# A change to a kernel

A Trainium2 kernel in raw Bass. Each change is traced through the code before it is run; then its result is given, and at the end why.

## The inputs

The reference program's inputs, by name, type and shape:

~~~text
x: float32 [3125, 128]
src: int32 [103125]
dst: int32 [103125]
edge_attr_64: float32 [103125, 64]
edge_type_64: int32 [103125]
edge_weight1: float32 [103125, 1]
node_vec1: float32 [3125, 1]
L0_gnn_query_embedding: float32 [1, 128]
L0_gnn_relation_embeddings: float32 [64, 128]
L0_gnn_Wq: float32 [256, 128]
L0_gnn_bq: float32 [128]
L0_gnn_Wk: float32 [256, 128]
L0_gnn_bk: float32 [128]
L0_gnn_Wv: float32 [128, 128]
L0_gnn_bv: float32 [128]
L0_gnn_Wo: float32 [128, 128]
L0_gnn_bo: float32 [128]
L1_gnn_W1: float32 [128, 128]
L1_gnn_a_src1: float32 [8, 16]
L1_gnn_a_dst1: float32 [8, 16]
L1_gnn_b1: float32 [128]
L1_gnn_W2: float32 [128, 128]
L1_gnn_a_src2: float32 [8, 16]
L1_gnn_a_dst2: float32 [8, 16]
L1_gnn_b2: float32 [128]
L2_gnn_Wq: float32 [128, 128]
L2_gnn_bq: float32 [128]
L2_gnn_Wk: float32 [128, 128]
L2_gnn_bk: float32 [128]
L2_gnn_Wv: float32 [128, 128]
L2_gnn_bv: float32 [128]
L2_gnn_We: float32 [64, 8]
L2_gnn_be: float32 [8]
L2_gnn_Wc1: float32 [1, 32]
L2_gnn_bc1: float32 [32]
L2_gnn_Wc2: float32 [32, 8]
L2_gnn_bc2: float32 [8]
L2_gnn_Wd1: float32 [1, 16]
L2_gnn_bd1: float32 [16]
L2_gnn_Wd2: float32 [16, 8]
L2_gnn_bd2: float32 [8]
L2_gnn_Wo: float32 [128, 128]
L2_gnn_bo: float32 [128]
L2_gnn_gamma: float32 [128]
L2_gnn_beta: float32 [128]
~~~

## The kernel

This version passes the check below. Parts that the changes do not touch are left out, as marked.

~~~python
from contextlib import ExitStack, contextmanager
import concourse.bass as bass
from concourse import mybir
ALU = mybir.AluOpType
ACT = mybir.ActivationFunctionType
AX = mybir.AxisListType
F32 = mybir.dt.float32
BF16 = mybir.dt.bfloat16
F16 = mybir.dt.float16
I32 = mybir.dt.int32
U32 = mybir.dt.uint32
P = 128
# ... lines 13 to 20 left out
EPS = 1e-5
# ... lines 22 to 29 left out
BANKC = 3
class Chain:
    def __init__(self, semaphore):
        self.semaphore, self.count = semaphore, 0
    def one(self):
        self.count += 1
        return 1
    def clear(self):
        count, self.count = self.count, 0
        return count
def heads(ap):
    return ap.rearrange("p (h d) -> p h d", h=HEADS)
def program(nc, a, out):
    N, D = a["x"].shape
    E = a["src"].shape[0]
    NB = -(-N // P)
    NPAD = NB * P
# ... lines 47 to 49 left out
    HD = D // HEADS
# ... lines 51 to 59 left out
    RMAX = (E + E // P) // RUN + 2 * NB
# ... lines 61 to 66 left out
    SCALE = 1.0 / HD ** 0.5
# ... lines 68 to 82 left out
    with ExitStack() as ctx:
        def sb(name, shape, dt=F32):
            return ctx.enter_context(nc.sbuf_tensor(name, shape, dt))
        made = {}
        scopes = [(ctx, made)]
        def s(name):
            for _, names in scopes:
                if name in names:
                    return names[name]
            owner, names = scopes[-1]
            names[name] = owner.enter_context(nc.semaphore(name))
            return names[name]
# ... lines 95 to 118 left out
        table = [dram(f"table{n}", [NPAD, w]) for n, w in enumerate([W0, W1, W1, W1, D, D])]
        ident = sb("ident", [P, P])
        ones = sb("ones", [P, P])
        zerob = sb("zerob", [P, P], BF16)
        zero_i = sb("zero_i", [RUN, REC], I32)
        before = sb("before", [P, P])
# ... lines 125 to 140 left out
        w_l2 = sb("w_l2", [P, 3 * D])
        b_l2 = sb("b_l2", [P, 3 * D])
# ... lines 143 to 155 left out
        xs = sb("xs", [P, NB, D])
# ... lines 157 to 175 left out
        rstd = sb("rstd", [P, 1])
        newt = sb("newt", [P, 1])
        hid = sb("hid", [P, D])
        hid_t = sb("hid_t", [P, D])
        den = sb("den", [P, HEADS])
        top = sb("top", [P, HEADS])
# ... lines 182 to 188 stand in the diff
        stage_i = sb("stage_i", [P, 1], I32)
        ss = sb("ss", [P, SLOTS + 1, HEADS])
        bank = [ctx.enter_context(nc.psum_tensor(f"bank{n}", [P, 512], F32)) for n in range(8)]
        ps_t, ps_p, ps_rel = bank[0][:, 0:P], bank[0][:, P:], bank[2:4]
        ps_got, ps_w = [bank[1], bank[5], bank[6]], bank[7]
        of_features = ExitStack()
        def fb(name, shape, dt=F32):
            return of_features.enter_context(nc.sbuf_tensor(name, shape, dt))
        dist = fb("dist", [EP, EC])
        with semaphores_of_a_stage(), ExitStack() as early:
            def eb(name, shape, dt=F32):
                return early.enter_context(nc.sbuf_tensor(name, shape, dt))
# ... lines 201 to 237 left out
            with nc.Block() as block:
# ... lines 239 to 307 left out
                def _(pool):
# ... lines 309 to 313 left out
                    pool.memset(wd2[:], 0.0).then_inc(ch.semaphore, ch.one())
                    pool.memset(wc2[:], 0.0).then_inc(ch.semaphore, ch.one())
                    pool.memset(ones[:], 1.0).then_inc(ch.semaphore, ch.one())
# ... lines 317 to 322 stand in the diff
                    pool.memset(ss[:], 1.0).then_inc(ch.semaphore, ch.one())
                    pool.wait_ge(ch.semaphore, ch.count)
                    pool.sem_inc(s("cleared"), 1)
                    pool.affine_select(out=ident[:], in_=ones[:], pattern=[[-1, P]], compare_op=ALU.is_equal,
# ... lines 327 to 337 left out
                    pool.sem_inc(ch.semaphore, -ch.clear())
# ... lines 339 to 344 left out
                def _(dve):
# ... lines 346 to 431 left out
                    with dve.Fori(0, DVE_RANKS) as b:
                        dve.tensor_scalar(greater[:], keyall[:], key[:, bass.ds(b, 1)], 0.0, ALU.is_gt, ALU.add,
                                          accum_out=rank[:, bass.ds(b, 1)]).then_inc(s("ranked"), 1)
# ... lines 435 to 543 left out
                def _(act):
# ... lines 545 to 548 left out
                    act.sem_inc(s("act_chain"), -1)
                    with act.Fori(DVE_RANKS, NB) as b:
                        act.activation(signs[:], keyall[:], ACT.Sign, bias=neg_key[:, bass.ds(b, 1)],
                                       accum_out=rank[:, bass.ds(b, 1)]).then_inc(s("act_chain"), 1)
                        act.wait_ge(s("act_chain"), 1)
                        act.sem_inc(s("act_chain"), -1)
# ... lines 555 to 559 left out
                    act.sem_inc(s("act_chain"), -1)
# ... lines 561 to 782 left out
            act.sem_inc(s("act_chain"), -1)
# ... lines 784 to 806 left out
            act.sem_inc(s("act_chain"), -1)
            act.dma_start(fts_d[:, bass.ds(t * CB, CB)], fts[k][:]).then_inc(s(f"fts_free{k}"), 16)
        with semaphores_of_a_stage(), ExitStack() as mid:
            def eb(name, shape, dt=F32):
                return mid.enter_context(nc.sbuf_tensor(name, shape, dt))
# ... lines 812 to 855 left out
            with nc.Block() as block:
                @block.gpsimd
                def _(pool):
                    total = runs_in_all(pool)
# ... lines 860 to 872 left out
                def _(dve):
# ... lines 874 to 917 left out
                    total = runs_in_all(dve)
                    with dve.Fori(0, total) as r:
# ... lines 920 to 952 left out
                        for k in range(RUN // 8):
                            dve.max(chosen[:, 40 + 8 * k:48 + 8 * k], keys[now][:]).then_inc(ch.semaphore, ch.one())
                            dve.wait_ge(ch.semaphore, ch.count)
                            if k < RUN // 8 - 1:
                                to = 3 - now
# ... lines 958 to 1016 left out
                def _(act):
# ... lines 1018 to 1023 left out
                        act.sem_inc(s("act_chain"), -1)
# ... lines 1025 to 1028 left out
                    def step(k, t, ahead=True, load=True):
                        if ahead:
                            act_copy_turned(act, 1 - k)
                        if load:
                            act_attr_load(act, 1 - k, t + 3)
                        act_store_features(act, k, t)
# ... lines 1035 to 1049 left out
                def _(pe):
# ... lines 1051 to 1058 left out
                    def step(k, ahead=True):
                        if ahead:
                            pe_turn_edges(pe, 1 - k)
                        pe_features(pe, k)
# ... lines 1063 to 1106 left out
        def edge_buffers(scope, n):
            def bb(name, shape, dt=F32):
                return scope.enter_context(nc.sbuf_tensor(f"{name}_{n}", shape, dt))
# ... lines 1110 to 1150 left out
        def dve_rsqrt(dve, ch, v, to, t, one_column=True):
            dve.tensor_scalar(to.bitcast(I32), v.bitcast(I32), -0.5, RSQRT_SEED, ALU.mult, ALU.add).then_inc(ch.semaphore, ch.one())
            dve.tensor_scalar(v, v, -0.5, None, ALU.mult).then_inc(ch.semaphore, ch.one())
            dve.wait_ge(ch.semaphore, ch.count)
            for _ in range(3):
                if one_column:
                    dve.tensor_scalar(t, to, to, v, ALU.mult, ALU.mult).then_inc(ch.semaphore, ch.one())
                    dve.wait_ge(ch.semaphore, ch.count)
                else:
                    dve.tensor_tensor(t, to, to, ALU.mult).then_inc(ch.semaphore, ch.one())
# ... lines 1161 to 1163 left out
                dve.scalar_tensor_tensor(to, t, 1.5, to, ALU.add, ALU.mult).then_inc(ch.semaphore, ch.one())
                dve.wait_ge(ch.semaphore, ch.count)
        def dve_centre(dve, ch, x):
            dve.bn_stats(st6[:], x).then_inc(ch.semaphore, ch.one())
            dve.wait_ge(ch.semaphore, ch.count)
            dve.bn_aggr(mv[:], st6[:]).then_inc(ch.semaphore, ch.one())
            dve.wait_ge(ch.semaphore, ch.count)
            dve.tensor_scalar(var[:], mv[:, 1:2], EPS, None, ALU.add).then_inc(ch.semaphore, ch.one())
            dve.tensor_scalar(hid[:], x, mv[:, 0:1], 0.0, ALU.subtract, ALU.max).then_inc(ch.semaphore, ch.one())
            dve.wait_ge(ch.semaphore, ch.count)
        def dve_seed(dve, ch):
            dve.tensor_scalar(rstd[:].bitcast(I32), var[:].bitcast(I32), -0.5, RSQRT_SEED, ALU.mult, ALU.add).then_inc(ch.semaphore, ch.one())
# ... lines 1176 to 1178 left out
        def dve_newton(dve, ch, steps):
            for _ in range(steps):
                dve.tensor_scalar(newt[:], rstd[:], rstd[:], var[:], ALU.mult, ALU.mult).then_inc(ch.semaphore, ch.one())
# ... lines 1182 to 1194 stand in the diff
            if normalise:
                dve_seed(dve, ch)
            dve.wait_ge(s("hid_turned"), 1)
            dve.sem_inc(s("hid_turned"), -1)
            dve.tensor_copy(hid_t[:], ps_t[:, 0:P]).then_inc(ch.semaphore, ch.one())
            dve.wait_ge(ch.semaphore, ch.count)
            dve.sem_inc(s("hid_t_ready"), 1)
            if normalise:
                dve_newton(dve, ch, 2)
            if meanwhile:
                meanwhile()
            dve.wait_ge(s("projected"), 1)
            dve.sem_inc(s("projected"), -1)
        def dve_table(dve, ch, b, number):
            order = perm if number == 6 else permr
            dve.tensor_copy(stage_i[:], order[:, bass.ds(b, 1)]).then_inc(ch.semaphore, ch.one())
            dve.wait_ge(ch.semaphore, ch.count)
            dve.sem_inc(s("table_ready"), 1)
        def blk(t, b, c0, c1):
            return t[:, bass.ds(b, 1), c0:c1].rearrange("p o c -> p (o c)")
        def dve_to_l0(dve, ch, b, wait, padding=False):
            dve.tensor_scalar(hid[:], blk(xs, b, 0, D), mvs[:, bass.ds(b, 1), 0], rstds[:, bass.ds(b, 1)], ALU.subtract, ALU.mult).then_inc(ch.semaphore, ch.one())
            dve.wait_ge(ch.semaphore, ch.count)
            dve.tensor_scalar(hid[:], hid[:], 0.0, None, ALU.max).then_inc(ch.semaphore, ch.one())
            dve.wait_ge(ch.semaphore, ch.count)
            dve_project(dve, ch)
            wait()
            dve.tensor_tensor(stage0[:, 0:D], ps_p[:, 0:D], b_l0[:, 0:D], ALU.add).then_inc(ch.semaphore, ch.one())
            dve.tensor_tensor(stage0[:, D:].rearrange("p (h v) -> p h v", h=HEADS)[:, :, 0:HD],
                              heads(ps_p[:, D:2 * D]), heads(b_l0[:, D:2 * D]), ALU.add).then_inc(ch.semaphore, ch.one())
            dve.tensor_copy(stage_i[:], permr[:, bass.ds(b, 1)]).then_inc(ch.semaphore, ch.one())
# ... lines 1226 to 1229 left out
            dve.sem_inc(s("table_ready"), 1)
            dve.tensor_tensor(blk(own0, b, 0, D), ps_p[:, 2 * D:3 * D], b_l0[:, 2 * D:], ALU.add).then_inc(ch.semaphore, ch.one())
# ... lines 1232 to 1234 left out
        def dve_to_conv(dve, ch, b, wait, number, meanwhile=None, normalise=False):
# ... lines 1236 to 1243 left out
            dve.tensor_scalar(stage1[:, D:W1], blk(own1, b, D, W1), padneg[:, bass.ds(b, 1)], None, ALU.add).then_inc(ch.semaphore, ch.one())
            dve.tensor_copy(stage1[:, 0:D], blk(own1, b, 0, D)).then_inc(ch.semaphore, ch.one())
            dve_table(dve, ch, b, number)
        def dve_softmax_mean(dve, ch, state, eps, to):
# ... lines 1248 to 1252 left out
            dve.tensor_tensor(heads(to), by_head[:, :, 0:HD], den[:].unsqueeze(2).broadcast_to([P, HEADS, HD]), ALU.mult).then_inc(ch.semaphore, ch.one())
            dve.wait_ge(ch.semaphore, ch.count)
        def after_l0(dve, ch, b, wait, meanwhile):
            dve_softmax_mean(dve, ch, work[:, SLOTS, 0:HV], 1e-8, hid[:])
            def prepare():
                dve.tensor_tensor(tmp[:], blk(xs, b, 0, D), bo0[:], ALU.add).then_inc(ch.semaphore, ch.one())
                dve.wait_ge(ch.semaphore, ch.count)
                if meanwhile:
                    meanwhile()
            dve_project(dve, ch, prepare)
            dve.tensor_tensor(blk(xs, b, 0, D), ps_p[:, 0:D], tmp[:], ALU.add).then_inc(ch.semaphore, ch.one())
            dve.wait_ge(ch.semaphore, ch.count)
            dve_centre(dve, ch, blk(xs, b, 0, D))
            dve_to_conv(dve, ch, b, wait, 1, normalise=True)
        def after_conv(n):
            def run(dve, ch, b, wait, meanwhile):
                dve.tensor_scalar(den[:], den[:], 1e-16, None, ALU.add).then_inc(ch.semaphore, ch.one())
                dve.wait_ge(ch.semaphore, ch.count)
                dve.reciprocal(den[:], den[:]).then_inc(ch.semaphore, ch.one())
                dve.wait_ge(ch.semaphore, ch.count)
                dve.tensor_tensor(heads(tmp[:]), heads(sum_c[:]), den[:].unsqueeze(2).broadcast_to([P, HEADS, HD]), ALU.mult).then_inc(ch.semaphore, ch.one())
                dve.wait_ge(ch.semaphore, ch.count)
                if n < 2:
                    dve.wait_ge(s("hid_free"), 1)
                    dve.sem_inc(s("hid_free"), -1)
                    dve.tensor_tensor(hid[:], tmp[:], b_g[min(n, 1)][:], ALU.add).then_inc(ch.semaphore, ch.one())
                    dve.wait_ge(ch.semaphore, ch.count)
                    dve.sem_inc(s("hid_ready"), 1)
# ... lines 1281 to 1304 stand in the diff
                act.wait_ge(s("act_chain"), 1)
                act.sem_inc(s("act_chain"), -1)
            act.wait_ge(s("hid_turned"), 1)
            act.sem_inc(s("hid_turned"), -1)
            act.activation(hid_t[:], ps_t[:, 0:P], ACT.Copy).then_inc(s("act_chain"), 1)
            done()
            act.sem_inc(s("hid_t_ready"), 1)
            act.sem_inc(s("hid_free"), 1)
            act.wait_ge(s("table_stored"), 16 * (before_this - 1) + 16 * (b + 1))
            act.wait_ge(s("projected"), 1)
            act.sem_inc(s("projected"), -1)
            act.activation(stage1[:, 0:D], ps_p[:, 0:D], ACT.Copy)
            act.activation(stage1[:, D:W1], ps_p[:, D:W1], ACT.Identity, bias=padneg[:, bass.ds(b, 1)]).then_inc(s("act_chain"), 1)
            done()
            act.sem_inc(s("table_ready"), 1)
# ... lines 1320 to 1332 stand in the diff
            dve.reciprocal(den[:], den[:]).then_inc(ch.semaphore, ch.one())
            dve.wait_ge(ch.semaphore, ch.count)
            dve.tensor_tensor(den[:], den[:], ss[:, SLOTS, :], ALU.mult).then_inc(ch.semaphore, ch.one())
            dve.wait_ge(ch.semaphore, ch.count)
            dve.tensor_tensor(heads(hid[:]), heads(blk(own2, b, D, 2 * D)), den[:].unsqueeze(2).broadcast_to([P, HEADS, HD]), ALU.mult).then_inc(ch.semaphore, ch.one())
            dve.wait_ge(ch.semaphore, ch.count)
            def prepare():
                dve.tensor_tensor(tmp[:], blk(own2, b, 2 * D, 3 * D), bo2[:], ALU.add).then_inc(ch.semaphore, ch.one())
                dve.tensor_tensor(tmp2[:], blk(xs, b, 0, D), bet[:], ALU.add).then_inc(ch.semaphore, ch.one())
                dve.wait_ge(ch.semaphore, ch.count)
                if meanwhile:
                    meanwhile()
            dve_project(dve, ch, prepare)
            dve.tensor_tensor(tmp[:], ps_p[:, 0:D], tmp[:], ALU.add).then_inc(ch.semaphore, ch.one())
            dve.wait_ge(ch.semaphore, ch.count)
            dve.bn_stats(st6[:], tmp[:]).then_inc(ch.semaphore, ch.one())
# ... lines 1349 to 1351 left out
            dve.tensor_scalar(var[:], mv[:, 1:2], EPS, None, ALU.add).then_inc(ch.semaphore, ch.one())
            dve.scalar_tensor_tensor(tmp[:], tmp[:], mv[:, 0:1], gam[:], ALU.subtract, ALU.mult).then_inc(ch.semaphore, ch.one())
# ... lines 1354 to 1356 left out
            dve.scalar_tensor_tensor(blk(xs, b, 0, D), tmp[:], rstd[:], tmp2[:], ALU.mult, ALU.add).then_inc(ch.semaphore, ch.one())
            dve.wait_ge(ch.semaphore, ch.count)
            dve_centre(dve, ch, blk(xs, b, 0, D))
            dve_seed(dve, ch)
            dve_newton(dve, ch, 2)
            wait()
            dve.tensor_scalar(stage2[:], hid[:], rstd[:], dis[:, bass.ds(b, 1)], ALU.mult, ALU.mult).then_inc(ch.semaphore, ch.one())
            dve.wait_ge(ch.semaphore, ch.count)
            dve.tensor_copy(blk(own0, b, 0, D), stage2[:]).then_inc(ch.semaphore, ch.one())
            dve_table(dve, ch, b, 5)
        def after_l3(dve, ch, b, wait, meanwhile):
            dve.tensor_scalar(tmp[:], sum_c[:], dis[:, bass.ds(b, 1)], None, ALU.mult).then_inc(ch.semaphore, ch.one())
# ... lines 1369 to 1439 left out
            act.sem_inc(s("act_chain"), -1)
# ... lines 1441 to 1445 left out
            act.sem_inc(s("act_chain"), -1)
# ... lines 1447 to 1464 left out
                act.sem_inc(s("act_chain"), -1)
# ... lines 1466 to 1473 left out
            act.sem_inc(s("act_chain"), -1)
# ... lines 1475 to 1496 left out
            pool.sem_inc(s("table_ready"), -1)
# ... lines 1498 to 1501 left out
        with ExitStack() as of_tables:
            def nb(name, shape, dt=F32):
                return of_tables.enter_context(nc.sbuf_tensor(name, shape, dt))
# ... lines 1505 to 1591 left out
        def edge_pass(number, width, source, start, chunk, after, act_copy, act_after, pe_after, stage, target,
                      types=False, features=False, copies=False, frees=1, makes_features=None):
            before_this = NB * (number + 1)
            this_pass[0] = number
            with nc.Block() as block:
# ... lines 1597 to 1622 left out
                def _(pool):
# ... lines 1624 to 1637 left out
                    def gathers(x, k):
                        for h in BODIES[x]:
                            pool.wait_ge(s(f"rows_free_{x}{h}"), frees)
                            pool.sem_inc(s(f"rows_free_{x}{h}"), -frees)
                            if h == 0:
                                pool.wait_ge(s(f"rows_free_{x}1"), frees)
                                pool.tensor_copy(idx[x][:], run_now[:, bass.ds(k * SLOTS, SLOTS)]).then_inc(ch.semaphore, ch.one())
                                pool.wait_ge(ch.semaphore, ch.count)
                                pool.sem_inc(ch.semaphore, -ch.clear())
                            for n in range(HALF):
                                c = h * HALF + n
                                pool.indirect_dma_start(rows_of(x, h, width)[:, n, :], None, source,
                                                        bass.IndirectOffsetOnAxis(ap=idx[x][:, c:c + 1].bitcast(U32), axis=0)).then_inc(landed(x, h), 16)
# ... lines 1651 to 1731 left out
                if pe_after:
                    @block.tensor
                    def _(pe):
# ... lines 1735 to 1758 left out
                        with pe.Fori(0, NB) as b:
                            if types:
                                walk(pe, b, make_k)
                                pe_project(pe, wo0[:], D)
# ... lines 1763 to 1765 left out
                            pe_after(pe)
# ... lines 1767 to 1770 left out
                                pe.wait_ge(s(f"rel_free{h}"), 1)
                                pe.sem_inc(s(f"rel_free{h}"), -1)
        def conv_pass(number, after, act_after, pe_after, stage, target, scope, makes_features=None):
# ... lines 1774 to 1780 stand in the diff
            idx_a, idx_r = bb("idx_a", [P, FIRST], I32), bb("idx_r", [P, MORE], I32)
            loc = bb("loc", [P, PC * P], F16)
            oh = bb("oh", [P, OHC, P], BF16)
# ... lines 1784 to 1798 left out
            with nc.Block() as block:
                @block.sync
                def _(sp):
# ... lines 1802 to 1833 left out
                    total = sp.value_load(rbounds[0:1, NB:NB + 1], min_val=2, max_val=RMAX)
# ... lines 1835 to 1847 left out
                def _(pool):
                    ch = Chain(s("pool_chain"))
                    def copied():
                        pool.wait_ge(ch.semaphore, ch.count)
                        pool.sem_inc(ch.semaphore, -ch.clear())
# ... lines 1853 to 1866 left out
                    def gathers(b):
                        r0, r1 = runs_of(pool, b)
                        with pool.Fori(r0, r1) as r:
                            turns = turns_of_overflow(pool, r)
                            gather_first()
                            with pool.Fori(0, turns) as i:
                                pool.wait_ge(s("land_r_free"), 1)
                                pool.sem_inc(s("land_r_free"), -1)
                                pool.tensor_copy(idx_r[:], run_now[:, bass.ds(i * MORE + FIRST, MORE)]).then_inc(ch.semaphore, ch.one())
                                copied()
                                for c in range(MORE):
                                    pool.indirect_dma_start(land_r[:, c, :], None, source,
# ... lines 1879 to 1897 stand in the diff
                    ch = Chain(s("dve_chain"))
                    def onehots():
                        dve.wait_ge(s("loc_in"), 16)
# ... lines 1901 to 1908 left out
                    def split(g, m):
                        dve.wait_ge(s(f"whole_in{g % 2}"), 16)
                        dve.sem_inc(s(f"whole_in{g % 2}"), -16)
                        to = tab[:, g * BANKC:g * BANKC + m]
                        w, x = whole[g % 2][:, 0:m], rest[:, 0:m]
                        dve.tensor_copy(to[:, :, 0], w).then_inc(ch.semaphore, ch.one())
                        dve.wait_ge(ch.semaphore, ch.count)
                        dve.tensor_tensor(x, w, to[:, :, 0], ALU.subtract).then_inc(ch.semaphore, ch.one())
                        dve.wait_ge(ch.semaphore, ch.count)
                        dve.sem_inc(s(f"whole_free{g % 2}"), 1)
                        dve.tensor_copy(to[:, :, 1], x).then_inc(ch.semaphore, ch.one())
                        dve.wait_ge(ch.semaphore, ch.count)
                        dve.tensor_tensor(x, x, to[:, :, 1], ALU.subtract).then_inc(ch.semaphore, ch.one())
                        dve.wait_ge(ch.semaphore, ch.count)
                        dve.tensor_copy(to[:, :, 2], x).then_inc(ch.semaphore, ch.one())
                        dve.wait_ge(ch.semaphore, ch.count)
                        dve.sem_inc(s("tab_ready"), 1)
                        dve.sem_inc(ch.semaphore, -ch.clear())
                    def weigh(b, of, first, n, free, meanwhile=None, behind=None):
                        now = sc[:, first:first + n]
                        dve.tensor_tensor(now, of[:, :, D:W1], slots(blk(own1, b, W1, D + REC), n), ALU.add).then_inc(ch.semaphore, ch.one())
# ... lines 1930 to 1932 left out
                        dve.tensor_reduce(top[:], sc[:, first:].rearrange("p s h -> p h s"), AX.X, ALU.max).then_inc(ch.semaphore, ch.one())
# ... lines 1934 to 1947 left out
                        loaded = behind() if behind else None
# ... lines 1949 to 1962 left out
                        dve.sem_inc(ch.semaphore, -ch.clear())
                        return loaded
                    def chunks(b):
                        m = sc[:, MC]
                        dve.tensor_copy(sum_c[:], blk(own1, b, 0, D)).then_inc(ch.semaphore, ch.one())
                        dve.memset(den[:], 1.0).then_inc(ch.semaphore, ch.one())
                        dve.tensor_tensor(m, blk(own1, b, D, W1), blk(own1, b, W1, D + REC), ALU.add).then_inc(ch.semaphore, ch.one())
# ... lines 1970 to 1972 left out
                        dve.sem_inc(ch.semaphore, -ch.clear())
                        r0, r1 = runs_of(dve, b)
                        with dve.Fori(r0, r1) as r:
# ... lines 1976 to 1978 left out
                            with dve.Fori(0, turns):
                                dve.wait_ge(s("rows_r_in"), 1)
                                dve.sem_inc(s("rows_r_in"), -1)
# ... lines 1982 to 1989 stand in the diff
                    chunks(0)
                    def finish(b, stored):
                        after(dve, ch, b, lambda: dve.wait_ge(s("table_stored"), stored), None)
                        dve.wait_ge(ch.semaphore, ch.count)
                        dve.sem_inc(ch.semaphore, -ch.clear())
                    with dve.Fori(1, NB) as b:
# ... lines 1996 to 2004 stand in the diff
                @block.scalar
                def _(act):
                    act.preload_act_table(ACT.Exp)
                    def take_rows():
                        act.wait_ge(s("rows_free"), 1)
                        act.sem_inc(s("rows_free"), -1)
                        for g, of in enumerate(columns):
                            m = len(of)
                            act.wait_ge(s(f"bank_full{g % full}"), 1)
                            act.sem_inc(s(f"bank_full{g % full}"), -1)
                            act.activation(rows[:, g * BANKC:g * BANKC + m].rearrange("p s w -> p (s w)"), got[g % full][:, 0:m * W1], ACT.Copy).then_inc(s(f"bank_free{g % full}"), 1)
                    def take_landed(r):
                        act.wait_ge(s(f"got_a{number}"), r * (16 * FIRST) + 16 * FIRST)
                        act.activation(rows[:, PC:], land_a[:], ACT.Copy).then_inc(s("act_chain"), 1)
                        act.wait_ge(s("act_chain"), 1)
                        act.sem_inc(s("act_chain"), -1)
                        act.sem_inc(s("land_a_free"), 1)
                        act.sem_inc(s("rows_in"), 1)
                    def exps(first):
                        act.wait_ge(s("shifted"), 1)
                        act.sem_inc(s("shifted"), -1)
                        act.activation(sc[:, MC], top[:], ACT.Copy)
                        act.activation(wt[:, first:], sh[:, first:], ACT.Exp).then_inc(s("exped"), 1)
                    def features_in(t, more):
                        act_copy_turned(act, 0)
                        if more:
# ... lines 2031 to 2037 stand in the diff
                            turns = turns_of_overflow(act, r)
                            take_rows()
# ... lines 2040 to 2045 stand in the diff
                                features_in(makes_features + b + 1, more > 1)
                    if makes_features:
                        act.sem_inc(s("fts_free0"), 16)
# ... lines 2049 to 2052 left out
                    block_of(0, 2, first=True)
                    with act.Fori(1, NB - 2) as b:
                        block_of(b, 2)
                    block_of(NB - 2, 1)
                    block_of(NB - 1, 0)
                    act_after(act, NB - 1, before_this)
# ... lines 2059 to 2062 left out
                def _(pe):
                    for k in range(full):
                        pe.sem_inc(s(f"bank_free{k}"), 1)
                    def get_rows(of_pass=False):
# ... lines 2067 to 2069 left out
                        for g, of in enumerate(columns):
                            pe.wait_ge(s(f"bank_free{g % full}"), 1)
                            pe.sem_inc(s(f"bank_free{g % full}"), -1)
                            for c in of:
                                parts = [(o, t, x) for o, t in pieces(c) for x in range(3)]
                                for n, (o, t, x) in enumerate(parts):
                                    if of_pass and t // BANKC == ready:
                                        ready += 1
                                        pe.wait_ge(s("tab_ready"), 1)
                                        pe.sem_inc(s("tab_ready"), -1)
# ... lines 2080 to 2086 stand in the diff
                        with pe.Fori(r0, r1):
# ... lines 2088 to 2100 stand in the diff
        def sum_pass(number, stage, target):
            before_this = NB * (number + 1)
            source = table[number]
# ... lines 2104 to 2118 left out
            with nc.Block() as block:
                @block.sync
                def _(sp):
# ... lines 2122 to 2139 left out
                    total = sp.value_load(rbounds[0:1, NB:NB + 1], min_val=2, max_val=RMAX)
# ... lines 2141 to 2152 left out
                def _(pool):
                    ch = Chain(s("pool_chain"))
                    def gathers(b):
                        r0, r1 = runs_of(pool, b)
                        with pool.Fori(r0, r1) as r:
                            turns = turns_of_overflow(pool, r)
                            pool.wait_ge(s("list_in"), 16)
                            pool.sem_inc(s("list_in"), -16)
                            pool.wait_ge(s("land_a_free"), 1)
                            pool.sem_inc(s("land_a_free"), -1)
                            pool.tensor_copy(run_now[:], run_idx[:]).then_inc(ch.semaphore, ch.one())
                            pool.wait_ge(ch.semaphore, ch.count)
                            pool.sem_inc(ch.semaphore, -ch.clear())
                            pool.sem_inc(s("list_free"), 1)
                            for c in range(FIRST):
                                pool.indirect_dma_start(land_a[:, c, :], None, source,
                                                        bass.IndirectOffsetOnAxis(ap=run_now[:, c:c + 1].bitcast(U32), axis=0)).then_inc(s("got_a_l3"), 16)
                            with pool.Fori(0, turns) as i:
                                pool.wait_ge(s("land_r_free"), 1)
                                pool.sem_inc(s("land_r_free"), -1)
                                pool.tensor_copy(idx_r[:], run_now[:, bass.ds(i * MORE + FIRST, MORE)]).then_inc(ch.semaphore, ch.one())
                                pool.wait_ge(ch.semaphore, ch.count)
                                pool.sem_inc(ch.semaphore, -ch.clear())
                                for c in range(MORE):
                                    pool.indirect_dma_start(land_r[:, c, :], None, source,
                                                            bass.IndirectOffsetOnAxis(ap=idx_r[:, c:c + 1].bitcast(U32), axis=0)).then_inc(s("got_r_l3"), 16)
# ... lines 2179 to 2185 left out
                def _(dve):
# ... lines 2187 to 2197 left out
                    def split(g, m):
                        dve.wait_ge(s(f"whole_in{g % 2}"), 16)
                        dve.sem_inc(s(f"whole_in{g % 2}"), -16)
                        to = tab[:, g * BANKC:g * BANKC + m]
# ... lines 2202 to 2262 left out
                def _(pe):
# ... lines 2264 to 2280 left out
                    total = pe.value_load(rbounds[0:1, NB:NB + 1], min_val=2, max_val=RMAX)
                    sum_rows(True)
                    with pe.Fori(1, total):
# ... lines 2284 to 2287 left out
        def pe_to_conv1(pe):
            pe_project(pe, w_g[0][:], D + REC)
        def pe_conv(pe):
            pe_project(pe, w_g[1][:], D + REC)
        (run_idx, run_now, idx, msk, left2, typ, typ_d, onehot, feat, ft, sc, sh, wt, sw,
         kk, work, prod, land) = edge_buffers(of_l0, 0)
        edge_pass(0, W0, table[0], start_l0, chunk_l0, after_l0, act_copy_l0, None, pe_to_conv1, stage1, table[1],
# ... lines 2295 to 2297 left out
        with ExitStack() as scope:
            conv_pass(1, after_conv(0), act_to_conv, pe_conv, stage1, table[2], scope)
        with ExitStack() as scope:
# ... lines 2301 to 2307 stand in the diff
            @block.sync
            def _(sp):
                with sp.If(is_unsorted(sp)):
# ... lines 2311 to 2330 left out
        with ExitStack() as scope:
            (run_idx, run_now, idx, msk, left2, typ, typ_d, onehot, feat, ft, sc, sh, wt, sw,
             kk, work, prod, land) = edge_buffers(scope, 4)
            edge_pass(4, D, table[4], start_l2, chunk_l2, after_l2, act_copy_l2, None,
                      lambda pe: pe_project(pe, wo2[:], D), stage2, table[5], features=True, copies=True)
        sum_pass(5, stage2, out)
# ... lines 2337 to 2354 left out
~~~

## The check

Each version is built for the chip and then run in the instruction-level simulator with its race detector on. The run must end, and the outputs must be finite and agree with the reference within bounds. A version can fail by a data race, a semaphore race, a deadlock, NaN or inf, wrong values, a read of memory that it has not written, or a refusal by the build. The simulator fills memory that was never written with NaN and refuses most reads of bytes that still belong to an earlier tile. The race detector takes semaphore waits and drains, with what follows from them, as order. Queue order serves between TensorE's matmuls and transposes, except in the row-tile case below; on another engine it does not order a compute instruction's write after an earlier compute instruction's read, whatever the distance. It also counts as data races, when nothing orders them, two engines on one PSUM bank and 32-partition quadrant, reads included; two matmuls from different row tiles of one tiling mode into one bank and quadrant; and two Pool instructions in which different Q7 cores both read or both write the same 16 partitions, the cores being counted from each operand's start partition. A wait on an engine's compute instruction covers its earlier compute instructions. Most reads of SBUF or PSUM bytes last written under another tensor's name are refused, padding included.

## Change 1, to the kernel above

~~~diff
--- before.py
+++ after.py
@@ -182,7 +182,10 @@
         sum_c = sb("sum_c", [P, D])
         tmp = sb("tmp", [P, D])
         tmp2 = sb("tmp2", [P, D])
-        col = sb("col", [P, 4])
+        col = sb("col", [P, 12])
+        logit = sb("logit", [P, D])
+        peak = sb("peak", [P, 1])
+        eps_c, three_halves = sb("eps_c", [P, 1]), sb("three_halves", [P, 1])
         stage0 = sb("stage0", [P, W0])
         stage1 = sb("stage1", [P, W1])
         stage2 = sb("stage2", [P, D])
@@ -317,6 +320,8 @@
                     pool.memset(before[:], 1.0).then_inc(ch.semaphore, ch.one())
                     pool.memset(head_of[:], 1.0).then_inc(ch.semaphore, ch.one())
                     pool.memset(stage0[:], 1.0).then_inc(ch.semaphore, ch.one())
+                    pool.memset(eps_c[:], EPS).then_inc(ch.semaphore, ch.one())
+                    pool.memset(three_halves[:], 1.5).then_inc(ch.semaphore, ch.one())
                     pool.iota(iota_r[:], [[1, P]], base=0, channel_multiplier=0, allow_small_or_imprecise_dtypes=True).then_inc(ch.semaphore, ch.one())
                     pool.iota(iota_p[:], [[0, 1]], base=0, channel_multiplier=1, allow_small_or_imprecise_dtypes=True).then_inc(ch.semaphore, ch.one())
                     pool.iota(node_id[:], [[P, NB]], base=0, channel_multiplier=1, allow_small_or_imprecise_dtypes=True).then_inc(ch.semaphore, ch.one())
@@ -1182,13 +1187,15 @@
                 dve.wait_ge(ch.semaphore, ch.count)
                 dve.scalar_tensor_tensor(rstd[:], newt[:], 1.5, rstd[:], ALU.add, ALU.mult).then_inc(ch.semaphore, ch.one())
                 dve.wait_ge(ch.semaphore, ch.count)
-        def pe_project(pe, w, n):
+        def pe_project(pe, w, n, bias=None):
             pe.wait_ge(s("hid_ready"), 1)
             pe.sem_inc(s("hid_ready"), -1)
             pe.transpose(ps_t[:, 0:P], hid[:], ident[:]).then_inc(s("hid_turned"), 1)
             pe.wait_ge(s("hid_t_ready"), 1)
             pe.sem_inc(s("hid_t_ready"), -1)
-            pe.matmul(ps_p[:, 0:n], hid_t[:], w, start=True, stop=True).then_inc(s("projected"), 1)
+            if bias is not None:
+                pe.matmul(ps_p[:, 0:n], ones[0:1, 0:P], bias, start=True, stop=False)
+            pe.matmul(ps_p[:, 0:n], hid_t[:], w, start=bias is None, stop=True).then_inc(s("projected"), 1)
         def dve_project(dve, ch, meanwhile=None, normalise=False):
             dve.wait_ge(ch.semaphore, ch.count)
             dve.sem_inc(s("hid_ready"), 1)
@@ -1281,24 +1288,15 @@
                     return
                 dve.tensor_tensor(tmp[:], tmp[:], b_g[1][:], ALU.add).then_inc(ch.semaphore, ch.one())
                 dve.wait_ge(ch.semaphore, ch.count)
-                dve.tensor_reduce(col[:, 0:1], tmp[:], AX.X, ALU.max).then_inc(ch.semaphore, ch.one())
+                dve.tensor_reduce(peak[:], tmp[:], AX.X, ALU.max).then_inc(ch.semaphore, ch.one())
+                dve.wait_ge(s("logit_free"), 1)
+                dve.sem_inc(s("logit_free"), -1)
                 dve.wait_ge(ch.semaphore, ch.count)
-                dve.tensor_scalar(tmp[:], tmp[:], col[:, 0:1], None, ALU.subtract).then_inc(ch.semaphore, ch.one())
+                dve.tensor_scalar(logit[:], tmp[:], peak[:], None, ALU.subtract).then_inc(ch.semaphore, ch.one())
+                dve.wait_ge(ch.semaphore, ch.count)
+                dve.tensor_tensor(blk(xs, b, 0, D), blk(xs, b, 0, D), logit[:], ALU.add).then_inc(ch.semaphore, ch.one())
                 dve.wait_ge(ch.semaphore, ch.count)
                 dve.sem_inc(s("logits_ready"), 1)
-                dve.wait_ge(s("log_sum"), 1)
-                dve.sem_inc(s("log_sum"), -1)
-                dve.scalar_tensor_tensor(blk(xs, b, 0, D), tmp[:], col[:, 2:3], blk(xs, b, 0, D), ALU.subtract, ALU.add).then_inc(ch.semaphore, ch.one())
-                dve.wait_ge(ch.semaphore, ch.count)
-                dve_centre(dve, ch, blk(xs, b, 0, D))
-                dve_project(dve, ch, meanwhile, normalise=True)
-                dve.tensor_scalar(blk(own2, b, 2 * D, 3 * D), hid[:], rstd[:], None, ALU.mult).then_inc(ch.semaphore, ch.one())
-                wait()
-                dve.scalar_tensor_tensor(blk(own2, b, 0, 2 * D), ps_p[:, 0:2 * D], rstd[:], b_l2[:, 0:2 * D], ALU.mult, ALU.add).then_inc(ch.semaphore, ch.one())
-                dve.scalar_tensor_tensor(stage2[:], ps_p[:, 2 * D:3 * D], rstd[:], b_l2[:, 2 * D:], ALU.mult, ALU.add).then_inc(ch.semaphore, ch.one())
-                dve.wait_ge(ch.semaphore, ch.count)
-                dve.tensor_scalar(blk(own2, b, 0, D), blk(own2, b, 0, D), SCALE, None, ALU.mult).then_inc(ch.semaphore, ch.one())
-                dve_table(dve, ch, b, 4)
             return run
         def act_to_conv(act, b, before_this):
             def done():
@@ -1320,13 +1318,43 @@
             act.activation(blk(own1, b, 0, D + REC), ps_p[:, 0:D + REC], ACT.Copy).then_inc(s("act_chain"), 1)
             done()
         def act_after_conv3(act, b, before_this):
+            x = blk(xs, b, 0, D)
+            total, lse, minus_lse, x_sum, minus_mean, squares, variance, log_var, seed, newton, rstd_c, shift = [col[:, n:n + 1] for n in range(12)]
+            def step(to, of, function, **more):
+                act.activation(to, of, function, **more).then_inc(s("act_chain"), 1)
+                act.wait_ge(s("act_chain"), 1)
+                act.sem_inc(s("act_chain"), -1)
             act.wait_ge(s("logits_ready"), 1)
             act.sem_inc(s("logits_ready"), -1)
-            act.activation(tmp2[:], tmp[:], ACT.Exp, accum_out=col[:, 1:2]).then_inc(s("act_chain"), 1)
-            act.wait_ge(s("act_chain"), 1)
-            act.sem_inc(s("act_chain"), -1)
-            act.activation(col[:, 2:3], col[:, 1:2], ACT.Ln).then_inc(s("log_sum"), 1)
-            act.preload_act_table(ACT.Exp)
+            step(tmp2[:], logit[:], ACT.Exp, accum_out=total)
+            act.sem_inc(s("logit_free"), 1)
+            step(lse, total, ACT.Ln)
+            step(minus_lse, lse, ACT.Copy, scale=-1.0)
+            step(x, x, ACT.Identity, bias=minus_lse, accum_out=x_sum)
+            step(minus_mean, x_sum, ACT.Copy, scale=-1.0 / D)
+            step(tmp2[:], x, ACT.Square, bias=minus_mean, accum_out=squares)
+            step(variance, squares, ACT.Identity, scale=1.0 / D, bias=eps_c[:])
+            step(log_var, variance, ACT.Ln)
+            step(seed, log_var, ACT.Exp, scale=-0.5)
+            step(newton, seed, ACT.Square)
+            step(newton, newton, ACT.Copy, scale=variance)
+            step(newton, newton, ACT.Identity, scale=-0.5, bias=three_halves[:])
+            step(rstd_c, newton, ACT.Copy, scale=seed)
+            step(shift, minus_mean, ACT.Copy, scale=rstd_c)
+            step(hid[:], x, ACT.Relu, scale=rstd_c, bias=shift)
+            act.sem_inc(s("hid_ready"), 1)
+            act.wait_ge(s("hid_turned"), 1)
+            act.sem_inc(s("hid_turned"), -1)
+            step(hid_t[:], ps_t[:, 0:P], ACT.Copy)
+            act.sem_inc(s("hid_t_ready"), 1)
+            act.activation(blk(own2, b, 2 * D, 3 * D), hid[:], ACT.Copy)
+            act.wait_ge(s("table_stored"), 16 * (before_this - 1) + 16 * (b + 1))
+            act.wait_ge(s("projected"), 1)
+            act.sem_inc(s("projected"), -1)
+            step(stage2[:], ps_p[:, 2 * D:3 * D], ACT.Copy)
+            act.sem_inc(s("table_ready"), 1)
+            act.activation(blk(own2, b, 0, D), ps_p[:, 0:D], ACT.Copy, scale=SCALE)
+            step(blk(own2, b, D, 2 * D), ps_p[:, D:2 * D], ACT.Copy)
         def after_l2(dve, ch, b, wait, meanwhile):
             dve.tensor_scalar(den[:], ss[:, SLOTS, :], 1e-30, None, ALU.max).then_inc(ch.semaphore, ch.one())
             dve.wait_ge(ch.semaphore, ch.count)
@@ -1774,7 +1802,8 @@
             before_this = NB * (number + 1)
             source = table[number]
             order = permr
-            by_dve = act_after is act_after_conv3
+            late = act_after is act_after_conv3
+            state_free = "logit_free" if late else "hid_free"
             def bb(name, shape, dt=F32):
                 return scope.enter_context(nc.sbuf_tensor(f"{name}_{number}", shape, dt))
             run_idx, run_now = bb("run_idx", [P, LISTW], I32), bb("run_now", [P, LISTW], I32)
@@ -1879,19 +1908,21 @@
                                                             bass.IndirectOffsetOnAxis(ap=idx_r[:, c:c + 1].bitcast(U32), axis=0)).then_inc(s(f"got_r{number}"), 16)
                             keep_list()
                     def store_rows(b, stored):
-                        if not by_dve:
-                            pool.wait_ge(s("table_stored"), stored)
-                            pool.tensor_copy(stage_i[:], order[:, bass.ds(b, 1)]).then_inc(ch.semaphore, ch.one())
-                            pool.wait_ge(ch.semaphore, ch.count)
-                            pool.sem_inc(ch.semaphore, -ch.clear())
+                        pool.wait_ge(s("table_stored"), stored)
+                        pool.tensor_copy(stage_i[:], order[:, bass.ds(b, 1)]).then_inc(ch.semaphore, ch.one())
+                        pool.wait_ge(ch.semaphore, ch.count)
+                        pool.sem_inc(ch.semaphore, -ch.clear())
                         scatter(pool, stage, target)
                     gather_first()
                     keep_list()
-                    gathers(0)
-                    with pool.Fori(1, NB) as b:
+                    behind = 2 if late else 1
+                    for b in range(behind):
                         gathers(b)
-                        store_rows(b - 1, 16 * (before_this - 1) + 16 * b)
-                    store_rows(NB - 1, 16 * (before_this + NB - 1))
+                    with pool.Fori(behind, NB) as b:
+                        gathers(b)
+                        store_rows(b - behind, 16 * (before_this - behind) + 16 * b)
+                    for b in range(NB - behind, NB):
+                        store_rows(b, 16 * (before_this + b))
                     pool.wait_ge(s("table_stored"), 16 * (before_this + NB))
                 @block.vector
                 def _(dve):
@@ -1982,8 +2013,7 @@
                                 weigh(b, rows_r[:], MC - MORE, MORE, "rows_r_free")
                     for name in ["land_a_free", "land_r_free", "rows_free", "rows_r_free"]:
                         dve.sem_inc(s(name), 1)
-                    if not by_dve:
-                        dve.sem_inc(s("hid_free"), 1)
+                    dve.sem_inc(s(state_free), 1)
                     onehots()
                     for g, m in enumerate(sizes):
                         split(g, m)
@@ -1996,9 +2026,8 @@
                         finish(b - 1, 16 * (before_this - 1) + 16 * b)
                         chunks(b)
                     finish(NB - 1, 16 * (before_this + NB - 1))
-                    if not by_dve:
-                        dve.wait_ge(s("hid_free"), 1)
-                        dve.sem_inc(s("hid_free"), -1)
+                    dve.wait_ge(s(state_free), 1)
+                    dve.sem_inc(s(state_free), -1)
                     for name in ["land_r_free", "rows_r_free", "land_a_free", "rows_in"]:
                         dve.wait_ge(s(name), 1)
                         dve.sem_inc(s(name), -1)
@@ -2031,7 +2060,7 @@
                             act_attr_load(act, 0, t + 1)
                     def block_of(b, more, first=False):
                         r0, r1 = runs_of(act, b)
-                        if not first:
+                        if not first and not late:
                             act_after(act, b - 1, before_this)
                         with act.Fori(r0, r1) as r:
                             exps(0)
@@ -2040,6 +2069,8 @@
                             take_landed(r + 1)
                             with act.Fori(0, turns):
                                 exps(MC - MORE)
+                        if not first and late:
+                            act_after(act, b - 1, before_this)
                         if makes_features:
                             act_store_features(act, 0, makes_features + b)
                             if more > 0:
@@ -2080,7 +2111,7 @@
                                     last = pe.matmul(got[g % full][:, (c - of[0]) * W1:(c - of[0] + 1) * W1], oh[:, o], tab[:, t, x],
                                                      start=n == 0, stop=n == len(parts) - 1, skip_group_check=True)
                             last.then_inc(s(f"bank_full{g % full}"), 1)
-                    def block_of(b, more):
+                    def block_of(b, more, first=False):
                         if makes_features:
                             pe_features(pe, 0)
                         r0, r1 = runs_of(pe, b)
@@ -2088,13 +2119,17 @@
                             get_rows()
                         if makes_features and more:
                             pe_turn_edges(pe, 0)
-                        pe_after(pe)
+                        if not late or not first:
+                            pe_after(pe)
                     if makes_features:
                         pe_turn_edges(pe, 0)
                     get_rows(True)
-                    with pe.Fori(0, NB - 1) as b:
+                    block_of(0, True, first=True)
+                    with pe.Fori(1, NB - 1) as b:
                         block_of(b, True)
                     block_of(NB - 1, False)
+                    if late:
+                        pe_after(pe)
                     for k in range(full):
                         pe.wait_ge(s(f"bank_free{k}"), 1)
                         pe.sem_inc(s(f"bank_free{k}"), -1)
@@ -2301,7 +2336,7 @@
             conv_pass(2, after_conv(1), act_to_conv, pe_conv, stage1, table[3], scope)
         own2 = sb("own2", [P, NB, 3 * D])
         with ExitStack() as scope:
-            conv_pass(3, after_conv(2), act_after_conv3, lambda pe: pe_project(pe, w_l2[:], 3 * D), stage2, table[4], scope)
+            conv_pass(3, after_conv(2), act_after_conv3, lambda pe: pe_project(pe, w_l2[:], 3 * D, b_l2[0:1]), stage2, table[4], scope)
         place_c = sb("place_c", [EP, 1], I32)
         ft_c = sb("ft_c", [EP, REC])
         with nc.Block() as block:
~~~

### Trace

1. Hunks in order.
- `col` goes from 4 to 12 columns; `logit`, `peak`, `eps_c` and `three_halves` are new SBUF tensors.
- Two Pool memsets fill `eps_c` and `three_halves`.
- `pe_project` gains `bias`: a K=1 matmul into bank 0, then the old matmul with `start=False`.
- `after_conv(2)` on Vector now ends at `logits_ready`, using `peak`, `logit` and `logit_free`.
- `act_after_conv3` takes over log-softmax, normalisation, projection, `own2` and `stage2`.
- `by_dve` becomes `late` and `state_free`.
- Pool `store_rows` always writes `stage_i`, and lags two blocks if late.
- Vector primes and drains `state_free`.
- Scalar runs `act_after(b - 1)` after block b's runs if late.
- PE peels block 0, skips its `pe_after` if late, and adds one at the end.
- Pass 3 passes `b_l2[0:1]`.

2. Names and widths. The unpacking lists total, lse, minus_lse, x_sum, minus_mean, squares, variance, log_var, seed, newton, rstd_c and shift: 12 names for `range(12)`. Growth is 32 bytes for `col`, 4*D for `logit`, and three single columns before padding. The full sum cannot be formed, and growth is small.

3. First writers. `eps_c` and `three_halves` are memset with `ch.one()` before `pool.wait_ge(ch.semaphore, ch.count)`, in an early block; Scalar reads them in pass 3. `logit` and `peak` are written by Vector before any read. Each column is written by a `step` before its use.

4. Does the bias matmul spoil bank 0? `ps_p = bank[0][:, P:]` starts at column 128. The printed slice `ps_p[:, 2 * D:3 * D]` was already read in the passing code, so 3D fits in the 384 remaining columns. The first matmul has `start=True`, clears the bits and writes the bias to all 128 output partitions. The second accumulates over the same columns. The clear leaves `ps_t` data alone, as the Trainium skill's PSUM page says only bits are cleared. Besides, both matmuls follow `pe.wait_ge(s("hid_t_ready"), 1)`, which Scalar raises after its waited copy of `ps_t`. `ones[0:1, 0:P]` is [1,128] and the bias is [1,3D], both starting at partition 0; the K=1 product adds `b_l2` row 0 to every row. Is this a pair from different row tiles? Both start in row 0, and one covers the full array, so they are not distinct row tiles of one mode. The matmul page says matmuls start and complete in program order.

5. Values. Vector forms x = xs + (tmp - peak). Scalar forms total = sum exp(logit), then x - ln total: the old log-softmax residual. minus_mean = -x_sum/D; variance = squares/D + EPS; seed = exp(-0.5 ln v); newton = 1.5 - 0.5·v·seed²; rstd_c = newton·seed. `hid` = relu(x·rstd - mean·rstd), equal to the old max(x-mean,0)·rstd since rstd is positive. The old code scaled the product afterwards; the new one scales before. The bias now enters through PE, and `own2[0:D]` is scaled after the bias, as before. total is at least about 1 and the variance is at least about EPS, so neither Ln meets zero. Precision of Ln and Exp is repaired by one Newton step, whose relative error is squared.

6. Scalar's own hazards. Each `step` increments and waits `act_chain`, so every scale or bias pointer is read after its writer completes, which the Vector page warns is needed for an accumulator output used as `scale`. The unwaited copies are `own2[2D:3D]` from `hid` and `own2[0:D]` from `ps_p`; both precede a waited step, whose wait covers them. The next write of `hid` is therefore ordered, and PE's transpose cannot touch bank 0 until a later `hid_ready`. `hid` read by PE is closed by `hid_turned`, and `hid_t` by `projected`.

7. Can Vector overwrite `logit` or raise `logits_ready` twice? `logit_free` starts at 1. finish(0): 1 to 0, write logit, add to xs, `logits_ready`=1. Scalar lowers it to 0, completes Exp, then sets `logit_free`=1. finish(1) needs that 1. The final finish leaves 0, Scalar sets 1, and Vector drains it. Xs block b is touched by Vector only before `logits_ready`, and Scalar never touches xs block b+1 early. `tmp` is no longer read by Scalar.

8. `tmp2` and `hid` are now used by Scalar while Vector runs `chunks`. Printed chunk lines use `sc`, `sum_c`, `den`, `top` and `own1`, not these. The inner lines of `weigh` are left out; printed evidence shows no conflict. `col` likewise has no other printed user, and `peak` is kept apart from it.

9. Table stores, before_this = 4·NB. Block 0: Scalar waits 16·4NB, all earlier stores. Pool's first late trip b=2 does `store_rows(0, 16*(before_this-2)+32)` = 16·4NB. Trip b=5 stores block 3 at 16(4NB+3). After the loop come NB-2 and NB-1 at 16(4NB+NB-2) and 16(4NB+NB-1). Every block once, in order. Scalar for block b waits 16(4NB+b), so block b-1's scatter has finished reading `stage2`. Pool writes `stage_i` under the same bound. `order` is `permr`, which `dve_table` picked for number 4. With behind=1 the numbers reduce to the old ones.

10. Is there a cycle? After block b's runs, Scalar does act_after(b-1), needing store of b-2. Pool does that after gathers(b). gathers(b) needs landing buffers released in block b's runs, all before Scalar enters act_after(b-1): the prefetch of the next block's first run only needs the preceding landing taken, and overflow turns of block b are consumed by `weigh` with `exps` in that block. Store of b-2 also needs act_after(b-2), done after block b-1. No cycle. For b=1, act_after(0) needs only old stores. At the end, act_after(NB-2) needs store NB-3, done in the last loop trip; act_after(NB-1) needs store NB-2, the first tail store.

11. Is Vector blocked? finish(b) needs Exp of act_after(b-1), which Scalar reaches after block b. Its `logits_ready` came from finish(b-1), before chunks(b). It closes. Chunks(b+1) may wait for `exps`, but act_after(b-1) asks nothing of it.

12. PE count and place. Late: block 0 none, blocks 1..NB-1 give NB-1, plus one at the end: NB. PE in block b first fills rows for the next run, which Scalar takes in block b before act_after(b-1), then serves that projection. Orders match. Non-late: block 0, NB-2 loop trips and the last make NB, as before.

13. Operand legality. Scalar reads PSUM and SBUF, writes SBUF in F32; pointer scale and immediate forms are the ACTIVATE inputs the ScalarE page describes. Removing `preload_act_table(ACT.Exp)` leaves table placement to the build. Whether the builder dislikes a pointer scale with Copy is not shown.

14. Weighing. No printed line yields a fault. The riskiest new access is Scalar's write of `stage2` with Pool two blocks behind; `act.wait_ge(s("table_stored"), 16 * (before_this - 1) + 16 * (b + 1))` closes it. Residual doubt lies in unseen uses of `tmp2` and the K=1 matmul. The forecast is a pass.

Verdict before the run: it passes the check (chance of passing: 80 in 100).

### Result

The version passed the check.

## Why change 1 passed

A near version failed with a data race:

~~~text
RaceCondition: Single-core race (core 0)
WRITE(col) without proper synchronization with prior op READ(col) which is Activation instruction #2677, but this WRITE is only synchronized with Activation instructions through #2675.
Prior Instruction I-9796 : ACT Activation out=[dt.float32@col_set+1:[[12, 128], [1, 1]]] in=[dt.float32@col_set:[[12, 128], [1, 1]], 0, 1, 0] func=ActivationFunctionType.Ln  update:S[act_chain]++1
Current Instruction I-9318 : DVE TensorReduce wait:S[dve_chain]>=4 out=[dt.float32@col_set:[[12, 128], [1, 1]]] in=[dt.float32@tmp_set:[[128, 128], [1, 128]]] op=AluOpType.max axis=AxisListType.X  update:S[dve_chain]++1
~~~

From that version to this one:

~~~diff
--- before.py
+++ after.py
@@ -185,4 +185,5 @@
         col = sb("col", [P, 12])
         logit = sb("logit", [P, D])
+        peak = sb("peak", [P, 1])
         eps_c, three_halves = sb("eps_c", [P, 1]), sb("three_halves", [P, 1])
         stage0 = sb("stage0", [P, W0])
@@ -1288,9 +1289,9 @@
                 dve.tensor_tensor(tmp[:], tmp[:], b_g[1][:], ALU.add).then_inc(ch.semaphore, ch.one())
                 dve.wait_ge(ch.semaphore, ch.count)
-                dve.tensor_reduce(col[:, 0:1], tmp[:], AX.X, ALU.max).then_inc(ch.semaphore, ch.one())
+                dve.tensor_reduce(peak[:], tmp[:], AX.X, ALU.max).then_inc(ch.semaphore, ch.one())
                 dve.wait_ge(s("logit_free"), 1)
                 dve.sem_inc(s("logit_free"), -1)
                 dve.wait_ge(ch.semaphore, ch.count)
-                dve.tensor_scalar(logit[:], tmp[:], col[:, 0:1], None, ALU.subtract).then_inc(ch.semaphore, ch.one())
+                dve.tensor_scalar(logit[:], tmp[:], peak[:], None, ALU.subtract).then_inc(ch.semaphore, ch.one())
                 dve.wait_ge(ch.semaphore, ch.count)
                 dve.tensor_tensor(blk(xs, b, 0, D), blk(xs, b, 0, D), logit[:], ALU.add).then_inc(ch.semaphore, ch.one())
~~~

The easiest place to break was the row maximum. Vector computes it before it waits on `logit_free`, while Scalar's chain for the previous block may still run, since late mode puts `act_after(act, b - 1, before_this)` behind the block's runs. The line that keeps this right is `dve.tensor_reduce(peak[:], tmp[:], AX.X, ALU.max)`: the printed lines use `peak` only on Vector, whose chain waits order its writes and reads.

The near version wrote the maximum to `col[:, 0:1]`. Scalar unpacks that column as `total`. The message names the pair: DVE `TensorReduce` I-9318 writing `col_set`, against ACT `Ln` I-9796 reading it, which is `step(lse, total, ACT.Ln)`. Vector was ordered only through Activation #2675, and the Ln is #2677.

Placing the reduce after the `logit_free` wait would still not order this pair (not run), because Scalar raises `logit_free` before the Ln. Before the change, the printed lines used column 0 on Vector alone; Scalar wrote columns 1 and 2, and Vector's wait on `log_sum`, raised by the Ln itself, ordered its read of column 2. The deciding rule is the check's: a write on one engine over what another engine reads must be ordered after the earlier read, by waits or drains and what follows from them.

On a chip. No chip run of this version is shown, and a pass in the simulator leaves that open.

The trace in hindsight. The forecast was right, though no step examined the access that decides it. Step 8 says "`peak` is kept apart from it" and gives no reason; step 7 tests only `logit`, `logits_ready`, xs and `tmp`, and leaves out that the reduce precedes the `logit_free` wait. Step 14 names `stage2` as the riskiest access; its wait does hold. Recounted: 12 column names; store bounds 16·4NB and, for trip b=5, 16(4NB+3); NB calls of `pe_after`. Steps 8 and 13 rested on left-out lines or a guess. The pass settles their doubts over `tmp2`, a pointer scale with Copy and table placement for the check, as well as step 14's K=1 matmul doubt.

To carry over. When work moves to another engine and is delayed so that it overlaps the next block, check each scratch column both engines use, and whether the remaining handshake is raised after its last read and waited on before its next write.
